# A change to a kernel

A Trainium2 kernel in raw Bass. Each change is traced through the code before it is run; then its result is given, and at the end why.

## The kernel

This version passes the check below. Parts that the changes do not touch are left out, as marked.

~~~python
import concourse.bass as bass
from concourse import mybir
from contextlib import ExitStack
def gnn_kernel(nc, a, out, stop_after=9):
    f32, bf16 = mybir.dt.float32, mybir.dt.bfloat16
    i32, u32, i16, u16 = mybir.dt.int32, mybir.dt.uint32, mybir.dt.int16, mybir.dt.uint16
    ALU, ACT, AX = mybir.AluOpType, mybir.ActivationFunctionType, mybir.AxisListType
    ds = bass.ds
    P = 128
    N, D = a["x"].shape
    E = a["src"].shape[0]
    NB = -(-N // P)
# ... lines 13 to 18 left out
    RW = D + H
    G = 8
    HALVES = 2
    TILES = -(-E // P)
    STEPS = -(-(TILES + NB - 1) // (G * HALVES)) * G * HALVES
    TILES = STEPS - NB + 1
    GROUPS = STEPS // G
    ROWS = TILES * P
    EP = 125
    EC = E // EP
    assert EP * EC == E and EC % (2 * G) == 0
    CH = -(-TILES // P)
    NO_KEY = 20000
# ... lines 32 to 38 left out
    list_d = [dram(f"edge_list{l}", [ROWS, 2], i32) for l in range(2)]
# ... lines 40 to 42 left out
    with ctx:
        def sb(name, shape, dt):
            return ctx.enter_context(nc.sbuf_tensor(name, shape, dt))
        def sem(name):
            return ctx.enter_context(nc.semaphore(name))
        X = sb("X", [P, NB, D], f32)
        TAB = sb("TAB", [P, NB, RW], f32)
        ACC = sb("ACC", [P, NB, RW], f32)
        U = sb("U", [P, 2, NB * RW], f32)
# ... lines 52 to 56 left out
        onehot = sb("onehot", [P, HALVES, G, P], f32)
        far = onehot[:, :, :, :].rearrange("p h g d -> p h (g d)").bitcast(bf16)
        ohT = sb("ohT", [P, G, P], bf16)
        other = [sb(f"other{l}", [P, STEPS], u16) for l in range(2)]
        rel_key = [sb(f"rel_key{l}", [P, STEPS + G], i16) for l in range(2)]
        block_of = [sb(f"block_of{l}", [1, STEPS + G], i32) for l in range(2)]
        idx_slot = sb("idx_slot", [P, HALVES, G], u32)
        rec_slot = sb("rec_slot", [EP, HALVES, G, 2], i32)
        first_tile = [sb(f"first_tile{l}", [1, NB], i32) for l in range(2)]
        dinv = sb("dinv", [P, NB], f32)
        stat = sb("stat", [P, 4, NB], f32)
        deg = sb("deg", [P, NB], f32)
# ... lines 69 to 72 left out
        T2s = U[:, 1, 0:NB * SPLIT * H].bitcast(bf16).rearrange("p (b s t) -> p b s t", s=SPLIT, t=2 * H)
        spread = U[:, 0, 0:G * H * P].rearrange("p (k h d) -> p k h d", h=H, d=P)
# ... lines 75 to 77 left out
        small = sb("small", [P, HALVES, G, H], f32)
        small2 = sb("small2", [P, HALVES, G, H], f32)
        tmax = sb("tmax", [P, G, H], f32)
        iota_row = sb("iota_row", [P, P], f32)
        ident = sb("ident", [P, P], f32)
        below = sb("below", [P, P], f32)
        ones = sb("ones", [P, P], f32)
        pad_rec = sb("pad_rec", [(ROWS - E) // 8, 8, 2], i32)
# ... lines 86 to 91 stand in the diff
        whh = sb("whh", [P, 3 * D], f32)
        vec_names = ["L0_gnn_b", "L1_gnn_b", "L2_gnn_b_in", "L2_gnn_b_out", "L3_gnn_b1", "L3_gnn_g1", "L3_gnn_beta1",
                     "L3_gnn_b2", "L3_gnn_g2", "L3_gnn_beta2", "L3_gnn_a1_src", "L3_gnn_a1_dst", "L3_gnn_a2_src",
                     "L3_gnn_a2_dst"]
# ... lines 96 to 102 left out
        stage, stageT = (onehot[:, :, :, :].rearrange("p h g d -> p (h g d)")[:, t * MG * D:(t + 1) * MG * D]
# ... lines 104 to 107 left out
        nn = sb("nn", [P, D], f32)
        gt = sb("gt", [P, D], f32)
        bn = ohT[:, :, :].rearrange("p g d -> p (g d)").bitcast(f32).rearrange("p (g d) -> p g d", d=P)
        PS = ctx.enter_context(nc.psum_tensor("PS", [P, 8, 512], f32))
# ... lines 112 to 118 stand in the diff
                     "weighted", "dve_chain", "var_ready", "sd_ready", "mm_src_ready", "stage_ready", "tr_done",
                     "stageT_ready", "mm_ready", "mm_used", "table_ready", "table_stored", "gru_src", "gru_stage",
                     "gru_tr", "gru_T", "gru_a", "gru_a2", "gru_a2T", "gru_aT", "gru_gates", "gru_rz", "gru_pre",
                     "gru_n", "gru_used", "bn_src", "bn_sum", "elu_src", "elu_exp", "self_logit", "self_w", "out_ready",
# ... lines 123 to 125 left out
        def need(eng, name, value):
            if not (isinstance(value, int) and value <= 0):
                eng.wait_ge(s[name], value)
        def pairs(eng, body, groups=GROUPS, peel_last=False):
            last = groups - HALVES if peel_last else groups
            for h in range(HALVES):
                body(h, h)
            with eng.Fori(HALVES, last - 1, HALVES) as g0:
                for h in range(HALVES):
                    body(g0 + h, h)
            for g in range(last, groups):
                body(g, g % HALVES)
# ... lines 138 to 154 left out
        ACCf = ACC[:, :, :].rearrange("p b f -> p (b f)")
        TABf = TAB[:, :, :].rearrange("p b f -> p (b f)")
        PSf = PS[:, :, :].rearrange("p b f -> p (b f)")
        src_i = ACCf[0:EP, 0:EC].bitcast(i32)
        dst_i = ACCf[0:EP, EC:2 * EC].bitcast(i32)
        key_block = ACCf[0:EP, 2 * EC:3 * EC]
        mask, scan, prod, pos = (U[0:EP, 0, t * EC:(t + 1) * EC] for t in range(4))
        rec = [TABf[0:EP, 2 * EC * l:2 * EC * (l + 1)].bitcast(i32).rearrange("p (j x) -> p j x", x=2) for l in range(2)]
        place = [onehot[0:EP, :, :, :].rearrange("p h g d -> p (h g d)")[:, 0:EC].bitcast(i32),
# ... lines 164 to 173 stand in the diff
            return PS[:, 6, 2 * H * SPLIT * k:2 * H * SPLIT * (k + 1)]
        @block.sync
        def _(sp):
# ... lines 177 to 182 stand in the diff
                sp.dma_start(vec[:, n, :], flat.partition_broadcast(P)).then_inc(s["vec_loaded"], 16)
            for n, name in enumerate(W_names):
                sp.dma_start(Wt[:, n, :], a[name]).then_inc(s["w_loaded"], 16)
            sp.dma_start(wih[:, :, :], a["L2_gnn_w_ih"].rearrange("(t p) n -> p t n", p=P)).then_inc(s["w_loaded"], 16)
            sp.dma_start(whh[:, :], a["L2_gnn_w_hh"]).then_inc(s["w_loaded"], 16)
            sp.dma_start(gru_b[:, 0, :], a["L2_gnn_b_ih"].rearrange("(o n) -> o n", o=1)).then_inc(s["w_loaded"], 16)
            sp.dma_start(gru_b[:, 1, :], a["L2_gnn_b_hh"].rearrange("(o n) -> o n", o=1)).then_inc(s["w_loaded"], 16)
            sp.wait_ge(s["pad_ready"], 3)
            sp.dma_start(X[:, 0:NB - 1, :], a["x"][0:(NB - 1) * P, :].rearrange("(b p) f -> p b f", p=P))\
              .then_inc(s["x_loaded"], 16)
            sp.dma_start(X[0:TAIL, NB - 1, :], a["x"][(NB - 1) * P:N, :]).then_inc(s["x_loaded"], 16)
            for l in range(2):
# ... lines 195 to 201 stand in the diff
                sp.dma_start(chunk[:, 0:CH - 1, :],
                             list_d[l][0:full, :].rearrange("(c q e) x -> q c (e x)", q=P, e=P))\
                  .then_inc(s["chunk_loaded"], 16)
                sp.dma_start(chunk[0:TILES - (CH - 1) * P, CH - 1, :],
                             list_d[l][full:ROWS, :].rearrange("(q e) x -> q (e x)", e=P))\
                  .then_inc(s["chunk_loaded"], 16)
            def spill_at(g):
                return spill_d[g] if isinstance(g, int) else spill_d[ds(g, 1), :, :].rearrange("g p r -> (g p) r")
            for n, (kind, l, t) in enumerate(PASSES):
                if t is not None and l == 0:
                    sp.wait_ge(s["table_ready"], t + 1)
                    sp.dma_start(table_d[t].rearrange("(b p) f -> p b f", p=P), TAB[:, :, :])\
                      .then_inc(s["table_stored"], 16)
                if kind == "max":
                    def store(g, h):
                        sp.wait_ge(landed_sem(n, h), landed(n, g, h))
# ... lines 218 to 220 left out
                if kind == "att":
                    for h in range(HALVES):
                        sp.wait_ge(s[f"spilled{h}"], 8 * max_base[n])
# ... lines 224 to 228 left out
            sp.wait_ge(s["w_loaded"], 16 * (len(W_names) + 4))
            sp.wait_ge(s["out_ready"], 1)
            sp.dma_start(out[0:(NB - 1) * P, :].rearrange("(b p) f -> p b f", p=P), X[:, 0:NB - 1, :])\
              .then_inc(s["out_stored"], 16)
            sp.dma_start(out[(NB - 1) * P:N, :], X[0:TAIL, NB - 1, :]).then_inc(s["out_stored"], 16)
            sp.wait_ge(s["out_stored"], 32)
        @block.gpsimd
        def _(pool):
            g_ = nc.gpsimd
            g_.memset(X[:, NB - 1, :], 0.0).then_inc(s["pad_ready"], 1)
            g_.memset(pad_rec[:, :, 0:1], NO_KEY).then_inc(s["pad_ready"], 1)
            g_.memset(pad_rec[:, :, 1:2], 0).then_inc(s["pad_ready"], 1)
            g_.iota(iota_row[:, :], pattern=[[1, P]], base=0, channel_multiplier=0,
                    allow_small_or_imprecise_dtypes=True).then_inc(s["const_ready"], 1)
            g_.memset(ones[:, :], 1.0).then_inc(s["const_ready"], 1)
            g_.memset(ident[:, :], 0.0).then_inc(s["const_ready"], 1)
            g_.memset(below[:, :], 0.0).then_inc(s["const_ready"], 1)
            pool.wait_ge(s["const_ready"], 4)
            g_.affine_select(out=ident[:, :], in_=ident[:, :], compare_op=ALU.not_equal, fill=1.0, base=0,
# ... lines 248 to 263 stand in the diff
                            out=list_d[l][:, :], out_offset=bass.IndirectOffsetOnAxis(ap=idx_slot[0:EP, h, k:k + 1], axis=0),
# ... lines 265 to 272 stand in the diff
                        pool.wait_ge(s["weights"], g + (att_base[n] + 1))
                        feats = rows[:, h, :, 0:D].rearrange("p g (h f) -> p g h f", f=FH)
                        g_.tensor_tensor(feats, feats, rows[:, h, :, D:RW].unsqueeze(3).broadcast_to([P, G, H, FH]),
                                         ALU.mult).then_inc(s["weighted"], 1)
                    pairs(pool, weigh)
                if t is None:
                    continue
                if n == FIRST_MAX:
                    for h in range(HALVES):
# ... lines 282 to 284 left out
                def gather(g, h, n=n, kind=kind, l=l, t=t):
                    if not (isinstance(g, int) and g + landed_base(n) < HALVES):
                        pool.wait_ge(landed_sem(n, h), (g - h) * (16 * G // 2) + 16 * G * (landed_base(n) // 2))
                        pool.sem_inc(s["pool_turn"])
                    g_.tensor_copy(idx_slot[:, h, :], other[l][:, ds(g * G, G)]).then_inc(s["idx_copied"], 1)
                    pool.wait_ge(s["idx_copied"], g + (gather_base[n] + 1))
                    pool.sem_inc(s["pool_turn"])
                    pool.wait_ge(s["groups_done"], g + (n * GROUPS - 1))
                    pool.sem_inc(s["pool_turn"])
                    if kind == "max" and not (isinstance(g, int) and g + max_base[n] < HALVES):
                        pool.wait_ge(s[f"spilled{h}"], (g - h) * 8 + 8 * max_base[n])
                        pool.sem_inc(s["pool_turn"])
# ... lines 297 to 302 left out
        def _(act):
# ... lines 304 to 310 left out
            def dense_copies(src):
# ... lines 312 to 314 left out
                with act.Fori(0, NMG, 1) as g:
                    c_.activation(stage[:, :, :], src[:, ds(g * MG, MG), 0:D], ACT.Copy).then_inc(s["stage_ready"], 1)
# ... lines 317 to 332 left out
            with act.Fori(0, NB, 1) as b:
                c_.activation(stage[:, 0, :], TAB[:, ds(b, 1), 0:D], ACT.Copy).then_inc(s["gru_stage"], 1)
                c_.activation(stage[:, 1, :], ACC[:, ds(b, 1), 0:D], ACT.Copy).then_inc(s["gru_stage"], 1)
                c_.activation(stage[:, 2, :], ACC2[:, ds(b, 1), 0:D], ACT.Copy).then_inc(s["gru_stage"], 1)
# ... lines 337 to 351 left out
            for j, n in enumerate(atts):
                dense_copies(UA)
                def spread_heads(g, h):
                    mb = max_base[n - 1]
                    act.wait_ge(s["onehot_ready"], g + ((n - 1) * GROUPS + 1))
                    act.wait_ge(landed_sem(n - 1, h), landed(n - 1, g, h))
                    for k in range(G):
                        if not (isinstance(g, int) and g + mb < 1):
                            act.wait_ge(s["max_ready"], g * G + ((mb - 1) * G + k + 1))
                        for hd in range(H - k % 2):
                            last = c_.activation(spread[:, k, hd, :], far[:, h, k * P:(k + 1) * P], ACT.Identity,
                                                 scale=FAR, bias=rows[:, h, k, D + hd:D + hd + 1])
                        last.then_inc(s["act_spread"], 1)
                pairs(act, spread_heads)
                def turn(g):
# ... lines 367 to 369 left out
                    c_.activation(ohT[:, :, :].rearrange("p k e -> p (k e)"), PSf[:, 6 * 512:6 * 512 + G * P], ACT.Copy)\
                      .then_inc(s["turn_copied"], 1)
                turn(0)
                def att(g, h):
                    act.wait_ge(s["logits"], g + (att_base[n] + 1))
                    c_.activation(rows[:, h, :, D:RW], small[:, h, :, :], ACT.Exp).then_inc(s["weights"], 1)
                    if not (isinstance(g, int) and g + 1 >= GROUPS):
                        turn(g + 1)
                pairs(act, att, peel_last=True)
# ... lines 379 to 381 left out
                act.wait_ge(s["elu_src"], j + 1)
                c_.activation(UB, UB, ACT.Exp).then_inc(s["elu_exp"], 1)
        @block.tensor
# ... lines 385 to 392 stand in the diff
            def turn_tables(l):
                for x in range(2):
                    pe.wait_ge(s["chunk_split"], 4 * l + 2 * x + 2)
                    for c in range(CH):
                        n = min(P, TILES - c * P)
                        last = t_.transpose(PSf[:, c * P:c * P + n], split[0:n, c, :], ident[0:n, 0:n])
                    last.then_inc(s["chunk_turned"], 1)
            mms = [0]
            def dense(weight):
# ... lines 402 to 405 left out
                with pe.Fori(0, NMG, 1) as g:
                    pe.wait_ge(s["stage_ready"], g + (NMG * n + 1))
                    for k in range(MG):
                        last = t_.transpose(PSf[:, k * P:(k + 1) * P], stage[:, k, :], ident[:, :])
                    last.then_inc(s["tr_done"], 1)
                    pe.wait_ge(s["stageT_ready"], g + (NMG * n + 1))
                    pe.wait_ge(s["mm_used"], g + (NMG * n + 1))
                    for k in range(MG):
                        last = t_.matmul(PSf[:, 1024 + k * P:1024 + (k + 1) * P], stageT[:, k, :], weight,
                                         start=True, stop=True)
                    last.then_inc(s["mm_ready"], 1)
            def psum_free(n, g):
                need(pe, "sums_used", n * GROUPS if isinstance(g, int) and g < HALVES else g + (n * GROUPS - 1))
            def sum_pass(n, kind, l):
                def body(g, h):
                    pe.wait_ge(s["onehot_ready"], g + (n * GROUPS + 1))
                    if kind == "agg":
                        pe.wait_ge(landed_sem(n, h), landed(n, g, h))
                    psum_free(n, g)
                    for k in range(G):
# ... lines 426 to 432 stand in the diff
            def max_pass(n):
                mb = max_base[n]
                def body(g, h):
                    if isinstance(g, int) and g == 0:
                        psum_free(n, g)
                    for k in range(G):
                        pe.wait_ge(s["act_spread"], g * G + (mb * G + k + 1))
                        if k % 2:
                            pe.wait_ge(s["dve_spread"], g * (G // 2) + (mb * (G // 2) + k // 2 + 1))
                        if not (isinstance(g, int) and g + mb < 1):
                            pe.wait_ge(s["max_used"], g * G + ((mb - 1) * G + k + 1))
                        for hd in range(H):
                            last = t_.transpose(PS[:, k, hd * P:(hd + 1) * P], spread[:, k, hd, :], ident[:, :])
                        last.then_inc(s["max_ready"], 1)
                    pe.wait_ge(s["max_ready"], g * G + (mb + 1) * G)
                    pe.sem_inc(s["groups_done"])
                pairs(pe, body)
            def att_pass(n):
                regs = [pe.alloc_register(f"pe_block{k}_{n}") for k in range(G)]
                def expand(g, h):
                    if isinstance(g, int) and g == 0:
                        psum_free(n, 0)
                    pe.wait_ge(s["onehot_ready"], g + (n * GROUPS + 1))
                    if not (isinstance(g, int) and g + att_base[n] < 1):
                        pe.wait_ge(s["logits"], g + att_base[n])
                    for k in range(G):
                        last = t_.transpose(PSf[:, 6 * 512 + k * P:6 * 512 + (k + 1) * P], onehot[:, h, k, :],
                                            ident[:, :])
                    last.then_inc(s["turned"], 1)
# ... lines 462 to 464 left out
                    for k in range(G):
                        last = t_.matmul(exp_slot(k), ohT[:, k, :], T2s[:, ds(blocks[k], 1), :, :].rearrange("p b s t -> p (b s t)"),
                                         start=True, stop=True)
                    last.then_inc(s["expanded"], 1)
                pe.wait_ge(s["t2_ready"], att_base[n] // GROUPS + 1)
                expand(0, 0)
                def body(g, h):
                    if not (isinstance(g, int) and g + 1 >= GROUPS):
                        expand(g + 1, 1 - h)
                    pe.wait_ge(s["weighted"], g + (att_base[n] + 1))
                    psum_free(n, g)
                    for k in range(G):
                        last = t_.matmul(agg_slot(h, k), onehot[:, h, k, :], rows[:, h, k, 0:RW], start=True, stop=True)
                    last.then_inc(s["groups_done"], 1)
# ... lines 479 to 502 left out
            with pe.Fori(0, NB, 1) as b:
                pe.wait_ge(s["gru_stage"], b * 3 + 3)
                for k in range(3):
                    last = t_.transpose(PS[:, 0, k * P:(k + 1) * P], stage[:, k, :], ident[:, :])
                last.then_inc(s["gru_tr"], 1)
# ... lines 508 to 512 left out
                for k in range(2):
                    last = t_.transpose(PS[:, 2, k * P:(k + 1) * P], a2[:, k, :], ident[:, :])
                last.then_inc(s["gru_a2T"], 1)
# ... lines 516 to 532 left out
        def _(dve):
            v_ = nc.vector
            chained = [0]
            def link(ins):
                chained[0] += 1
                ins.then_inc(s["dve_chain"], 1)
                dve.wait_ge(s["dve_chain"], chained[0])
            def looped(i, per):
                count = [0]
                start = chained[0]
                def link_in(ins, ahead=0):
                    count[0] += 1
                    assert count[0] <= per
                    ins.then_inc(s["dve_chain"], 1)
# ... lines 547 to 558 stand in the diff
                                        accum_out=cnt[0:EP, 0, ds(b, 1)]))
# ... lines 560 to 566 stand in the diff
                link(v_.tensor_tensor(start, upto, total, ALU.subtract))
                link(v_.tensor_copy(cnt_i[0:1, :], start[0:1, :]))
                link(v_.tensor_scalar(first_tile[l][:, :], cnt_i[0:1, :], 7, None, ALU.arith_shift_right))
                link(v_.tensor_tensor(start, start, PS[0:EP, 1, 0:NB], ALU.add))
                with dve.Fori(0, NB, 1) as b:
                    lk = looped(b, 4)
                    lk(v_.tensor_scalar(mask, key_block, iota_row[0:EP, ds(b, 1)], None, ALU.is_equal))
                    lk(v_.tensor_tensor_scan(scan, mask, mask, cnt[0:EP, 3, ds(b, 1)], ALU.add, ALU.max))
                    lk(v_.tensor_tensor(prod, mask, scan, ALU.mult))
                    lk(v_.tensor_tensor(pos, pos, prod, ALU.add))
# ... lines 577 to 616 stand in the diff
            def over_features(st):
                return st.unsqueeze(2).broadcast_to([P, NB, D])
            def sqrt_by_act():
                tick["var"] += 1
                dve.sem_inc(s["var_ready"])
                dve.wait_ge(s["sd_ready"], tick["var"])
            def norm_relu(dst):
                var, mean = stat[:, 0, :], stat[:, 1, :]
                link(v_.tensor_reduce(mean, X[:, :, :], AX.X, ALU.add))
                link(v_.tensor_scalar(mean, mean, 1.0 / D, None, ALU.mult))
                link(v_.tensor_tensor(dst, X[:, :, :], over_features(mean), ALU.subtract))
                link(v_.tensor_tensor(UB, dst, dst, ALU.mult))
                link(v_.tensor_reduce(var, UB, AX.X, ALU.add))
# ... lines 630 to 632 left out
                link(v_.scalar_tensor_tensor(dst, dst, 0.0, over_features(mean), ALU.max, ALU.mult))
            def dense_results(take):
                n = tick["mm"]
                tick["mm"] += 1
                dve.sem_inc(s["mm_src_ready"])
                with dve.Fori(0, NMG, 1) as g:
                    dve.wait_ge(s["mm_ready"], g + (NMG * n + 1))
                    take(PSf[:, 1024:1024 + MG * D].rearrange("p (k f) -> p k f", f=D), ds(g * MG, MG))\
                        .then_inc(s["mm_used"], 1)
                dve.wait_ge(s["mm_used"], NMG * (n + 1) + 1)
            regs = [dve.alloc_register(f"dve_block{k}") for k in range(G)]
            def blocks_of(l, g):
# ... lines 645 to 654 stand in the diff
            def add_sums(n, l, g, h, accs, lk):
                dve.wait_ge(s["groups_done"], g + (n * GROUPS + 1))
                for k, b in enumerate(blocks_of(l, g)):
                    acc = accs[k % len(accs)]
                    at = (slice(None), ds(b, 1)) + (slice(None),) * (len(acc.shape) - 2)
# ... lines 660 to 678 stand in the diff
                    for k in range(1, G, 2):
                        v_.tensor_scalar(spread[:, k, H - 1, :], far[:, h, k * P:(k + 1) * P], FAR,
                                         rows[:, h, k, RW - 1:RW], ALU.mult, ALU.add).then_inc(s["dve_spread"], 1)
                    for k in range(G):
                        dve.wait_ge(s["max_ready"], g * G + (max_base[n] * G + k + 1))
                        v_.tensor_reduce(tmax[:, k, :], PS[:, k, :].rearrange("p (h e) -> p h e", e=P), AX.X, ALU.max)\
                          .then_inc(s["max_used"], 1)
                    lk = looped(g, G)
                    dve.wait_ge(s["max_used"], g * G + (max_base[n] + 1) * G)
                    for k, b in enumerate(blocks):
                        m = M[:, k % 2, ds(b, 1), :]
                        lk(v_.tensor_tensor(m, m, tmax[:, k, :].unsqueeze(1), ALU.max), ahead=0 if k == G - 1 else 1)
                    dve.sem_inc(s["sums_used"])
                pairs(dve, body, peel_last=True)
                chained[0] += GROUPS * G
# ... lines 694 to 701 left out
            def att_pass(n):
                PER = 4 + G
                make_onehot(n, 0, 0, 0)
                def body(g, h):
                    first = looped(g, PER)
                    dve.wait_ge(s["expanded"], g + (att_base[n] + 1))
                    first(v_.tensor_reduce(terms[:, :, :], PS[:, 6, 0:2 * H * G * SPLIT]
                                           .rearrange("p (g s t) -> p g t s", s=SPLIT, t=2 * H), AX.X, ALU.add))
                    dve.wait_ge(s[f"reload{h}"], reloaded(n, g, h))
                    first(v_.tensor_tensor(small[:, h, :, :], rows[:, h, :, D:RW], terms[:, :, 0:H], ALU.add))
                    first(v_.scalar_tensor_tensor(small2[:, h, :, :], small[:, h, :, :], SLOPE, small[:, h, :, :],
                                                  ALU.mult, ALU.max))
                    first(v_.tensor_tensor(small[:, h, :, :], small2[:, h, :, :], terms[:, :, H:2 * H], ALU.subtract))
                    dve.sem_inc(s["logits"])
                    if not (isinstance(g, int) and g + 1 >= GROUPS):
                        make_onehot(n, 0, g + 1, 1 - h)
                    if isinstance(g, int) and g == 0:
                        dve.sem_inc(s["dve_chain"], G)
                    else:
                        add_sums(n, 0, g - 1, 1 - h, (ACC[:, :, :], ACC_ODD), first)
                pairs(dve, body, peel_last=True)
                chained[0] += GROUPS * PER + G
                start = chained[0] - G
                count = [0]
                def last(ins, ahead=0):
                    count[0] += 1
                    ins.then_inc(s["dve_chain"], 1)
                    dve.wait_ge(s["dve_chain"], start + count[0] - ahead)
                add_sums(n, 0, GROUPS - 1, (GROUPS - 1) % HALVES, (ACC[:, :, :], ACC_ODD), last)
                link(v_.tensor_tensor(ACC[:, :, :], ACC[:, :, :], ACC_ODD, ALU.add))
# ... lines 732 to 746 stand in the diff
            if stop_after < 1:
                link(v_.tensor_tensor(X[:, :, :], UA, over_features(deg[:, :]), ALU.add))
                return finish()
            link(v_.tensor_scalar(dinv[:, :], deg[:, :], 1.0, None, ALU.add))
# ... lines 751 to 766 stand in the diff
            link(v_.scalar_tensor_tensor(X[:, :, :], UA, 0.0, X[:, :, :], ALU.max, ALU.add))
            if stop_after < 2:
                return finish()
            norm_relu(TAB[:, :, 0:D])
            dve.sem_inc(s["table_ready"])
            link(v_.memset(ACC[:, :, :], 0.0))
            sum_pass(2, 0, ACC[:, :, :])
            link(v_.tensor_tensor(UA, ACC[:, :, 0:D], TAB[:, :, 0:D], ALU.add))
            dense_results(lambda ps, blk: v_.tensor_tensor(X[:, blk, :], X[:, blk, :], ps, ALU.add))
            link(v_.tensor_tensor(X[:, :, :], X[:, :, :], over_nodes(V("L1_gnn_b")), ALU.add))
# ... lines 777 to 779 left out
            dve.sem_inc(s["table_ready"])
            link(v_.memset(ACC[:, :, :], 0.0))
# ... lines 782 to 792 left out
            dve.sem_inc(s["gru_src"])
            with dve.Fori(0, NB, 1) as b:
                lk = looped(b, 8)
# ... lines 796 to 799 left out
                dve.sem_inc(s["gru_a2"])
# ... lines 801 to 803 left out
                dve.sem_inc(s["gru_pre"])
# ... lines 805 to 814 left out
            for j in range(layers):
# ... lines 816 to 820 left out
                dve.sem_inc(s["table_ready"])
# ... lines 822 to 834 left out
                dve.sem_inc(s["t2_ready"])
# ... lines 836 to 839 left out
                dve.sem_inc(s["self_logit"])
# ... lines 841 to 849 left out
                dve.sem_inc(s["bn_src"])
# ... lines 851 to 855 left out
                dve.sem_inc(s["bn_src"])
# ... lines 857 to 865 left out
                dve.sem_inc(s["elu_src"])
# ... lines 867 to 891 left out
~~~

## The check

Each version is built for the chip and then run in the instruction-level simulator with its race detector on. The run must end, and the outputs must be finite and agree with the reference within bounds. A version can fail by a data race, a semaphore race, a deadlock, NaN or inf, wrong values, a read of memory that it has not written, or a refusal by the build. The simulator fills memory that was never written with NaN and refuses most reads of bytes that still belong to an earlier tile.

## Change 1, to the kernel above

~~~diff
--- before.py
+++ after.py
@@ -86,6 +86,11 @@
         step_cnt = sb("step_cnt", [P, 2], f32)
         cnt = sb("cnt", [P, 4, NB], f32)
         cnt_i = sb("cnt_i", [P, NB], i32)
+        ones16 = sb("ones16", [P, 1], bf16)
+        next_key = sb("next_key", [EP, 2], i32)
+        next_block = sb("next_block", [EP, 1], f32)
+        falls = sb("falls", [EP, 2], f32)
+        unsorted = sb("unsorted", [1, 1], i32)
         W_names = ["L0_gnn_W", "L1_gnn_W", "L2_gnn_W_in", "L2_gnn_W_out", "L3_gnn_W1", "L3_gnn_W2"]
         Wt = sb("Wt", [P, len(W_names), D], f32)
         wih = sb("wih", [P, 2, 3 * D], f32)
@@ -112,7 +117,8 @@
         s = {}
         for name in ["edges_loaded", "vec_loaded", "w_loaded", "x_loaded", "const_ready", "pad_ready", "pad_stored",
                      "counts_ready", "prefix_ready", "placed0", "placed1", "rec_copied", "rec_landed0", "rec_landed1",
-                     "rec_issued", "scattered", "chunk_loaded", "chunk_split", "chunk_turned", "chunk_free",
+                     "rec_issued", "listed0", "listed1", "next_loaded", "order_ready",
+                     "order_summed", "unsorted_known", "rec_stored", "table_chain", "chunk_loaded", "chunk_split", "chunk_turned", "chunk_free",
                      "tables_ready", "idx_copied", "pool_turn", "rows_landed0", "rows_landed1", "rows_landed2", "rows_landed3",
                      "onehot_ready", "groups_done", "sums_used", "far_ready", "max_ready", "max_used", "spilled0",
                      "spilled1", "reload0", "reload1", "turned", "turn_copied", "act_spread", "dve_spread", "expanded", "logits", "weights",
@@ -164,10 +170,15 @@
                  rows[0:EP, :, :, :].rearrange("p h g r -> p (h g r)")[:, 0:EC].bitcast(i32)]
         chunk = ACCf[:, 0:CH * 2 * P].bitcast(i32).rearrange("p (c r) -> p c r", r=2 * P)
         split = ACCf[:, CH * 2 * P:CH * 3 * P].rearrange("p (c e) -> p c e", e=P)
-        tile_tab = U[:, 1, 0:2 * TILES]
-        step_tab = U[:, 1, 2 * TILES:2 * TILES + STEPS + TILES]
-        block_row = U[0:1, 0, 0:STEPS + TILES]
-        zero_row = U[0:1, 0, STEPS + TILES:STEPS + 2 * TILES]
+        tabs = U[:, :, :].rearrange("p t f -> p (t f)").bitcast(i16)
+        key_tab, other_tab = (tabs[:, x * 2 * TILES:(x + 1) * 2 * TILES] for x in range(2))
+        key_step, other_step, block_row = (tabs[:, 4 * TILES + x * (STEPS + TILES):4 * TILES + (x + 1) * (STEPS + TILES)]
+                                           for x in range(3))
+        block_row = block_row[0:1, :]
+        zero_row = tabs[0:1, 4 * TILES + 3 * (STEPS + TILES):5 * TILES + 3 * (STEPS + TILES)]
+        step_sum = U[:, 1, 0:STEPS]
+        step_upto = U[:, 1, STEPS:2 * STEPS + 1]
+        block_upto = U[:, 1, 2 * STEPS + 2:2 * STEPS + 3 + NB]
         def agg_slot(h, k):
             return PS[:, 3 * h + k // PER_BANK, (k % PER_BANK) * RW:(k % PER_BANK) * RW + RW]
         def exp_slot(k):
@@ -177,6 +188,8 @@
             for t, name in ((0, "src"), (1, "dst")):
                 sp.dma_start((src_i, dst_i)[t],
                              a[name].rearrange("(p j) -> p j", p=EP)).then_inc(s["edges_loaded"], 16)
+            sp.dma_start(next_key[0:EP - 1, 0:1], a["dst"].rearrange("(p j) -> p j", p=EP)[1:EP, 0:1])\
+              .then_inc(s["next_loaded"], 16)
             for n, name in enumerate(vec_names):
                 v = a[name]
                 flat = v if len(v.shape) == 1 else v.rearrange("h f -> (h f)")
@@ -195,7 +208,7 @@
                 sp.dma_start(list_d[l][E:ROWS, :].rearrange("(p j) x -> p j x", j=8), pad_rec[:, :, :])\
                   .then_inc(s["pad_stored"], 16)
             for l in range(2):
-                sp.wait_ge(s["scattered"], l + 1)
+                sp.wait_ge(s[f"listed{l}"], 1)
                 sp.wait_ge(s["pad_stored"], 32)
                 sp.wait_ge(s["chunk_free"], l + 1)
                 full = (CH - 1) * P * P
@@ -248,16 +261,23 @@
                              pattern=[[-1, P]], channel_multiplier=1).then_inc(s["const_ready"], 1)
             g_.affine_select(out=below[:, :], in_=below[:, :], compare_op=ALU.is_ge, fill=1.0, base=0,
                              pattern=[[-1, P]], channel_multiplier=1).then_inc(s["const_ready"], 1)
-            for l in range(2):
+            pool.wait_ge(s["placed0"], 2)
+            pool.wait_ge(s["unsorted_known"], 1)
+            breaks = pool.value_load(unsorted[0:1, 0:1], min_val=0, max_val=E)
+            with pool.If(breaks == 0):
+                g_.dma_start(list_d[0][0:E, :].rearrange("(p j) x -> p j x", p=EP), rec[0]).then_inc(s["rec_stored"], 16)
+                pool.wait_ge(s["rec_stored"], 16)
+                pool.sem_inc(s["listed0"])
+            def scatter_list(l, before):
                 pool.wait_ge(s[f"placed{l}"], 3)
-                def scatter(g, h, l=l):
+                def scatter(g, h):
                     n_col = EC // G
-                    if not (isinstance(g, int) and g + l * n_col < HALVES):
-                        pool.wait_ge(s[f"rec_landed{h}"], (g - h) * 64 + l * n_col * 64)
+                    if not (isinstance(g, int) and g + before * n_col < HALVES):
+                        pool.wait_ge(s[f"rec_landed{h}"], (g - h) * 64 + before * n_col * 64)
                         pool.sem_inc(s["pool_turn"])
                     g_.tensor_copy(rec_slot[:, h, :, :], rec[l][:, ds(g * G, G), :]).then_inc(s["rec_copied"], 1)
                     g_.tensor_copy(idx_slot[0:EP, h, :], place[l][:, ds(g * G, G)]).then_inc(s["rec_copied"], 1)
-                    pool.wait_ge(s["rec_copied"], g * 2 + (2 + l * n_col * 2))
+                    pool.wait_ge(s["rec_copied"], g * 2 + (2 + before * n_col * 2))
                     pool.sem_inc(s["pool_turn"])
                     for k in range(G):
                         g_.indirect_dma_start(
@@ -265,8 +285,11 @@
                             in_=rec_slot[:, h, k, :], in_offset=None).then_inc(s[f"rec_landed{h}"], 16)
                 pairs(pool, scatter, EC // G)
                 for h in range(HALVES):
-                    pool.wait_ge(s[f"rec_landed{h}"], 64 * (EC // G) * (l + 1))
-                pool.sem_inc(s["scattered"])
+                    pool.wait_ge(s[f"rec_landed{h}"], 64 * (EC // G) * (before + 1))
+                pool.sem_inc(s[f"listed{l}"])
+            scatter_list(1, 0)
+            with pool.If(breaks != 0):
+                scatter_list(0, 1)
             for n, (kind, l, t) in enumerate(PASSES):
                 if kind == "att":
                     def weigh(g, h, n=n):
@@ -385,8 +408,11 @@
         def _(pe):
             t_ = nc.tensor
             pe.wait_ge(s["const_ready"], 6)
-            for l in range(2):
-                pe.wait_ge(s["counts_ready"], l + 1)
+            pe.wait_ge(s["order_ready"], 1)
+            t_.matmul(PS[0:EP, 2, 0:2], ones[0:EP, 0:EP], falls[:, :], start=True, stop=True)\
+              .then_inc(s["order_summed"], 1)
+            for turn in range(2):
+                pe.wait_ge(s["counts_ready"], turn + 1)
                 t_.matmul(PS[0:EP, 0, 0:NB], ones[0:EP, 0:EP], cnt[0:EP, 0, :], start=True, stop=True)
                 t_.matmul(PS[0:EP, 1, 0:NB], below[0:EP, 0:EP], cnt[0:EP, 0, :], start=True, stop=True)\
                   .then_inc(s["prefix_ready"], 1)
@@ -426,7 +452,7 @@
                         if kind == "agg":
                             last = t_.matmul(agg_slot(h, k), onehot[:, h, k, :], rows[:, h, k, 0:RW], start=True, stop=True)
                         else:
-                            last = t_.matmul(agg_slot(h, k)[:, 0:1], onehot[:, h, k, :], ones[:, 0:1],
+                            last = t_.matmul(PS[:, 3 * h, k:k + 1], far[:, h, k * P:(k + 1) * P], ones16[:, :],
                                              start=True, stop=True)
                     last.then_inc(s["groups_done"], 1)
                 pairs(pe, body)
@@ -547,12 +573,26 @@
                     need(dve, "dve_chain", i * per + (start + count[0] - ahead))
                 return link_in
             tick = dict(placed=0, var=0, mm=0, table=0)
-            def place_list(l, key, oth):
+            def block_of_keys(key):
                 turn_i = mask.bitcast(i32)
                 link(v_.tensor_scalar(turn_i, key, 7, None, ALU.arith_shift_right))
                 link(v_.tensor_copy(key_block, turn_i))
+            def records(l, key, oth):
                 v_.tensor_copy(rec[l][:, :, 0], key).then_inc(s[f"placed{l}"], 1)
                 v_.tensor_copy(rec[l][:, :, 1], oth).then_inc(s[f"placed{l}"], 1)
+            def check_order():
+                dve.wait_ge(s["next_loaded"], 16)
+                link(v_.memset(falls[:, :], 0.0))
+                link(v_.tensor_tensor(mask[:, 0:EC - 1], key_block[:, 0:EC - 1], key_block[:, 1:EC], ALU.is_gt))
+                link(v_.tensor_reduce(falls[:, 0:1], mask[:, 0:EC - 1], AX.X, ALU.add))
+                link(v_.tensor_scalar(next_key[0:EP - 1, 1:2], next_key[0:EP - 1, 0:1], 7, None, ALU.arith_shift_right))
+                link(v_.tensor_copy(next_block[0:EP - 1, :], next_key[0:EP - 1, 1:2]))
+                link(v_.tensor_tensor(falls[0:EP - 1, 1:2], key_block[0:EP - 1, EC - 1:EC], next_block[0:EP - 1, :],
+                                      ALU.is_gt))
+                dve.sem_inc(s["order_ready"])
+                dve.wait_ge(s["order_summed"], 1)
+                v_.tensor_reduce(unsorted[:, :], PS[0:1, 2, 0:2], AX.X, ALU.add).then_inc(s["unsorted_known"], 1)
+            def place_list(l, turn):
                 with dve.Fori(0, NB, 1) as b:
                     lk = looped(b, 1)
                     lk(v_.tensor_scalar(mask, key_block, iota_row[0:EP, ds(b, 1)], 0.0, ALU.is_equal, ALU.add,
@@ -560,7 +600,7 @@
                 chained[0] += NB
                 link(v_.memset(pos, -1.0))
                 dve.sem_inc(s["counts_ready"])
-                dve.wait_ge(s["prefix_ready"], l + 1)
+                dve.wait_ge(s["prefix_ready"], turn + 1)
                 total, upto, start = (cnt[0:EP, t, :] for t in (1, 2, 3))
                 link(v_.tensor_copy(total, PS[0:EP, 0, 0:NB]))
                 link(v_.tensor_tensor_scan(upto, total, total, 0.0, ALU.add, ALU.max))
@@ -577,40 +617,37 @@
                 chained[0] += 4 * NB
                 v_.tensor_copy(place[l], pos).then_inc(s[f"placed{l}"], 1)
                 dve.wait_ge(s[f"placed{l}"], 3)
-            def step_tables(l):
-                link(v_.memset(zero_row, 0.0))
-                link(v_.memset(step_cnt[:, 0:2], 0.0))
+            def tile_tables(l):
                 dve.wait_ge(s["chunk_loaded"], 32 * (l + 1))
                 tail = TILES - (CH - 1) * P
-                for x in range(2):
+                for x, tab in ((0, key_tab), (1, other_tab)):
                     v_.tensor_copy(split[:, 0:CH - 1, :],
                                    chunk[:, 0:CH - 1, :].rearrange("p c (e x) -> p c e x", x=2)[:, :, :, x])\
                       .then_inc(s["chunk_split"], 1)
                     v_.tensor_copy(split[0:tail, CH - 1, :],
                                    chunk[0:tail, CH - 1, :].rearrange("p (e x) -> p e x", x=2)[:, :, x])\
                       .then_inc(s["chunk_split"], 1)
-                    link(v_.memset(tile_tab[:, TILES:2 * TILES], 0.0 if x else float(NO_KEY)))
+                    link(v_.memset(tab[:, TILES:2 * TILES], 0 if x else NO_KEY))
                     dve.wait_ge(s["chunk_turned"], 2 * l + x + 1)
-                    link(v_.tensor_copy(tile_tab[:, 0:TILES], PSf[:, 0:TILES]))
-                    with dve.Fori(0, NB, 1) as b:
-                        lk = looped(b, 1 if x else 4)
-                        t0 = dve.value_load(first_tile[l][0:1, ds(b, 1)], min_val=0, max_val=TILES - 1)
-                        if x == 0:
-                            lk(v_.tensor_scalar(step_tab[:, ds(t0 + b, TILES)], tile_tab[:, ds(t0, TILES)],
-                                                step_cnt[:, 0:1], None, ALU.add))
-                            lk(v_.tensor_scalar(block_row[:, ds(t0 + b, TILES)], zero_row, step_cnt[0:1, 1:2], None,
-                                                ALU.add))
-                            lk(v_.tensor_scalar(step_cnt[:, 0:1], step_cnt[:, 0:1], -float(P), None, ALU.add))
-                            lk(v_.tensor_scalar(step_cnt[:, 1:2], step_cnt[:, 1:2], 1.0, None, ALU.add))
-                        else:
-                            lk(v_.tensor_scalar(step_tab[:, ds(t0 + b, TILES)], tile_tab[:, ds(t0, TILES)],
-                                                0.0, None, ALU.add))
-                    chained[0] += NB * (1 if x else 4)
-                    if x == 0:
-                        link(v_.tensor_copy(rel_key[l][:, 0:STEPS], step_tab[:, 0:STEPS]))
-                        link(v_.tensor_copy(block_of[l][:, 0:STEPS], block_row[:, 0:STEPS]))
-                    else:
-                        link(v_.tensor_copy(other[l][:, :], step_tab[:, 0:STEPS]))
+                    link(v_.tensor_copy(tab[:, 0:TILES], PSf[:, 0:TILES]))
+                link(v_.memset(zero_row, 0))
+                link(v_.memset(step_cnt[:, 0:2], 0.0))
+            def step_tables_of_block(l, b):
+                def lk(i, ins):
+                    ins.then_inc(s["table_chain"], 1)
+                    dve.wait_ge(s["table_chain"], b * 5 + (NB * 5 * l + i))
+                t0 = dve.value_load(first_tile[l][0:1, ds(b, 1)], min_val=0, max_val=TILES - 1)
+                lk(1, v_.tensor_scalar(key_step[:, ds(t0 + b, TILES)], key_tab[:, ds(t0, TILES)],
+                                       step_cnt[:, 0:1], None, ALU.add))
+                lk(2, v_.tensor_scalar(other_step[:, ds(t0 + b, TILES)], other_tab[:, ds(t0, TILES)],
+                                       0.0, None, ALU.add))
+                lk(3, v_.tensor_scalar(block_row[:, ds(t0 + b, TILES)], zero_row, step_cnt[0:1, 1:2], None, ALU.add))
+                lk(4, v_.tensor_scalar(step_cnt[:, 0:1], step_cnt[:, 0:1], -float(P), None, ALU.add))
+                lk(5, v_.tensor_scalar(step_cnt[:, 1:2], step_cnt[:, 1:2], 1.0, None, ALU.add))
+            def finish_tables(l):
+                link(v_.tensor_copy(rel_key[l][:, 0:STEPS], key_step[:, 0:STEPS]))
+                link(v_.tensor_copy(other[l][:, :], other_step[:, 0:STEPS]))
+                link(v_.tensor_copy(block_of[l][:, 0:STEPS], block_row[:, 0:STEPS]))
                 dve.sem_inc(s["tables_ready"])
             def over_nodes(v):
                 return v.unsqueeze(1).broadcast_to([P, NB, D])
@@ -645,10 +682,9 @@
                 dve.sem_inc(s["dve_turn"])
                 dve.load(regs, block_of[l][0:1, ds(g * G, G)])
                 return [dve.snap(r, min_val=0, max_val=NB - 1) for r in regs]
-            def make_onehot(n, l, g, h, op=ALU.is_equal):
+            def make_onehot(n, l, g, h, op=ALU.is_equal, ring16=False):
                 need(dve, "groups_done", n * GROUPS + g - 1 if isinstance(g, int) else g + (n * GROUPS - 1))
-                out = onehot[:, h, :, :] if op == ALU.is_equal else \
-                    far[:, h, 0:G * P].rearrange("p (g d) -> p g d", d=P)
+                out = far[:, h, 0:G * P].rearrange("p (g d) -> p g d", d=P) if ring16 else onehot[:, h, :, :]
                 v_.tensor_tensor(out, iota_row[:, :].unsqueeze(1).broadcast_to([P, G, P]),
                                  rel_key[l][:, ds(g * G, G)].unsqueeze(2).broadcast_to([P, G, P]), op)\
                   .then_inc(s["onehot_ready"], 1)
@@ -660,19 +696,50 @@
                     term = agg_slot(h, k)[:, 0:1] if len(acc.shape) == 2 else agg_slot(h, k).unsqueeze(1)
                     lk(v_.tensor_tensor(acc[at], acc[at], term, ALU.add), ahead=0 if k == G - 1 else len(accs) - 1)
                 dve.sem_inc(s["sums_used"])
-            def sum_pass(n, l, *accs):
+            def degree_pass(n, l):
+                make_onehot(n, l, 0, 0, ring16=True)
+                def body(g, h):
+                    if not (isinstance(g, int) and g + 1 >= GROUPS):
+                        make_onehot(n, l, g + 1, 1 - h, ring16=True)
+                    dve.wait_ge(s["groups_done"], g + (n * GROUPS + 1))
+                    v_.tensor_copy(step_sum[:, ds(g * G, G)], PS[:, 3 * h, 0:G]).then_inc(s["sums_used"], 1)
+                pairs(dve, body, peel_last=True)
+                link(v_.memset(step_upto[:, 0:1], 0.0))
+                dve.wait_ge(s["sums_used"], (n + 1) * GROUPS)
+                link(v_.tensor_tensor_scan(step_upto[:, 1:], step_sum, step_sum, 0.0, ALU.add, ALU.max))
+                link(v_.tensor_copy(block_upto[:, NB:NB + 1], step_upto[:, STEPS:STEPS + 1]))
+                with dve.Fori(0, NB, 1) as b:
+                    lk = looped(b, 1)
+                    t0 = dve.value_load(first_tile[l][0:1, ds(b, 1)], min_val=0, max_val=TILES - 1)
+                    lk(v_.tensor_copy(block_upto[:, ds(b, 1)], step_upto[:, ds(t0 + b, 1)]))
+                chained[0] += NB
+                link(v_.tensor_tensor(deg[:, :], block_upto[:, 1:NB + 1], block_upto[:, 0:NB], ALU.subtract))
+            def sum_pass(n, l, *accs, beside=None):
                 make_onehot(n, l, 0, 0)
                 def body(g, h):
                     if not (isinstance(g, int) and g + 1 >= GROUPS):
                         make_onehot(n, l, g + 1, 1 - h)
                     add_sums(n, l, g, h, accs, looped(g, G))
-                pairs(dve, body, peel_last=True)
+                if beside is None:
+                    pairs(dve, body, peel_last=True)
+                else:
+                    for h in range(HALVES):
+                        body(h, h)
+                    with dve.Fori(0, NB, 1) as b:
+                        for h in range(HALVES):
+                            body(b * HALVES + (HALVES + h), h)
+                        beside(b)
+                    with dve.Fori(HALVES * (NB + 1), GROUPS - HALVES - 1, HALVES) as g0:
+                        for h in range(HALVES):
+                            body(g0 + h, h)
+                    for h in range(HALVES):
+                        body(GROUPS - HALVES + h, h)
                 chained[0] += GROUPS * G
             def max_pass(n):
-                make_onehot(n, 0, 0, 0, ALU.not_equal)
+                make_onehot(n, 0, 0, 0, ALU.not_equal, ring16=True)
                 def body(g, h):
                     if not (isinstance(g, int) and g + 1 >= GROUPS):
-                        make_onehot(n, 0, g + 1, 1 - h, ALU.not_equal)
+                        make_onehot(n, 0, g + 1, 1 - h, ALU.not_equal, ring16=True)
                     blocks = blocks_of(0, g)
                     dve.wait_ge(landed_sem(n, h), landed(n, g, h))
                     dve.wait_ge(s["onehot_ready"], g + (n * GROUPS + 1))
@@ -732,15 +799,24 @@
             dve.wait_ge(s["const_ready"], 6)
             dve.wait_ge(s["edges_loaded"], 32)
             dve.sem_inc(s["mm_used"])
-            place_list(0, dst_i, src_i)
-            place_list(1, src_i, dst_i)
+            link(v_.memset(ones16[:, :], 1.0))
+            block_of_keys(dst_i)
+            records(0, dst_i, src_i)
+            check_order()
+            block_of_keys(src_i)
+            records(1, src_i, dst_i)
+            place_list(1, 0)
+            block_of_keys(dst_i)
+            place_list(0, 1)
             dve.sem_inc(s["chunk_free"])
-            step_tables(0)
+            tile_tables(0)
             dve.sem_inc(s["chunk_free"])
+            with dve.Fori(0, NB, 1) as b:
+                step_tables_of_block(0, b)
+            finish_tables(0)
             dve.wait_ge(s["x_loaded"], 32)
             norm_relu(UA)
-            link(v_.memset(deg[:, :], 0.0))
-            sum_pass(0, 0, deg[:, :])
+            degree_pass(0, 0)
             dve.wait_ge(s["vec_loaded"], 16 * len(vec_names))
             def finish():
                 dve.sem_inc(s["out_ready"])
@@ -751,16 +827,17 @@
             sqrt_by_act()
             link(v_.reciprocal(stat[:, 2, :], dinv[:, :]))
             link(v_.tensor_copy(dinv[:, :], stat[:, 2, :]))
-            dve.wait_ge(s["scattered"], 2)
+            dve.wait_ge(s["listed1"], 1)
             link(v_.memset(TAB[:, :, D:RW], 1.0))
             def scaled(ps, blk):
                 return v_.tensor_tensor(TAB[:, blk, 0:D], ps, dinv[:, blk].unsqueeze(2).broadcast_to([P, MG, D]),
                                         ALU.mult)
             dense_results(scaled)
             dve.sem_inc(s["table_ready"])
-            step_tables(1)
+            tile_tables(1)
             link(v_.memset(ACC[:, :, :], 0.0))
-            sum_pass(1, 0, ACC[:, :, :])
+            sum_pass(1, 0, ACC[:, :, :], beside=lambda b: step_tables_of_block(1, b))
+            finish_tables(1)
             link(v_.tensor_tensor(UA, ACC[:, :, 0:D], TAB[:, :, 0:D], ALU.add))
             link(v_.tensor_tensor(UA, UA, over_features(dinv[:, :]), ALU.mult))
             link(v_.tensor_tensor(UA, UA, over_nodes(V("L0_gnn_b")), ALU.add))
~~~

### Trace

1. The diff in order.
   - New tiles: `ones16` (bf16), `next_key`, `next_block`, `falls`, `unsorted`.
   - Semaphores: `scattered` goes. `listed0/1`, `next_loaded`, `order_ready`, `order_summed`, `unsorted_known`, `rec_stored` and `table_chain` come.
   - Tables in `U` become int16 views (`tabs`), and `step_sum`, `step_upto`, `block_upto` sit in `U[:, 1]`.
   - SP: a load of `next_key`; the chunk loads wait on `listed{l}`.
   - Pool: list 0 is either one plain DMA or a scatter under an `If`; list 1 is scattered first.
   - PE: an order matmul into bank 2; degree matmuls in bf16 into banks 0 and 3.
   - DVE: `check_order`, `place_list(l, turn)`, split table building, `degree_pass`, and `sum_pass(..., beside=)`.

2. Views in `U`. `tabs` has 4·NB·RW int16 elements. The old code needed 3·TILES+STEPS floats in one half. The new code needs 4T+3(S+T)+T = 8T+3S int16, below 4·(3T+S), so it fits. A write at `ds(t0 + b, TILES)` ends at most at (T-1)+(NB-1)+T = S+T-1, inside S+T. `zero_row` holds exactly T elements. Keys up to `NO_KEY` 20000, node ids and block numbers all fit int16.

3. Order check. `falls` is memset whole, so row EP-1 of column 1 is 0 and not NaN. `next_key[0:EP-1, 0:1]` is loaded and `next_loaded` >= 16 is waited before the shift reads it; row 124 is never read. PE waits `order_ready` 1, and DVE waits `order_summed` before reading `PS[0:1, 2, 0:2]`. That reduce is a legal PSUM read with a 4-byte SBUF output. Pool waits `unsorted_known` 1 before `value_load`. Every byte has a writer.

4. Could Pool read `rec[0]` early? `records` gives two increments of `placed0`; the third comes only in `place_list(0, 1)`, later on the same engine. The Trainium skill's PSUM page says the VectorE queue is strict FIFO, so value 2 means both record copies are done. The unsorted branch goes on to wait 3 inside `scatter_list`, which covers `place[0]`.

5. Scatter counts. For list 1, `before`=0: g=0,1 skip the wait; g=2 waits (2-0)·64 = 128 = eight DMAs of 16. The end wait is 64·EC/G per half. For list 0 under the `If`, `before`=1: g=0 waits n_col·64, which is list 1's whole total, and `rec_copied` continues at n_col·2+2. Exactly one branch increments `listed0`. Neither semaphore is waited on afterwards with a count that depends on the branch.

6. Do DVE writes overtake Pool's reads? `rec` lies in TAB, `place[0]` in onehot, `place[1]` in rows. The sorted DMA is waited through `rec_stored` 16, then `listed0`, then SP's chunk load, then `chunk_loaded` 32, all before DVE touches onehot in `degree_pass`. List 1 may still be scattering then, but the degree pass touches U, onehot, PSUM and `deg`. TAB is first overwritten after `dve.wait_ge(s["listed1"], 1)`. List 0 finished earlier, through `chunk_loaded`. Closed by those two chains.

7. Place order on PE and DVE. `place_list(1, 0)` waits `prefix_ready` 1 and `place_list(0, 1)` waits 2, matching PE's `turn` loop. ACC holds src, dst and `key_block` until the first `chunk_free`, which follows both. SP loads list 0, then list 1, needing `chunk_free` 1 and 2. The second increment follows `tile_tables(0)`, where `chunk_turned` has already proved the chunk was split. No cycle: Pool's list 1 needs `placed0` 2, the order check, in the sorted branch the end of list 0's store (`rec_stored` 16), and `placed1`.

8. Table chain. Each block makes 5 increments. For l=0, b=0 it waits 1..5; b=NB-1 ends at 5·NB. For l=1 it starts at 5·NB+1. Every instruction is waited on at once, so the same-engine read of `step_cnt` after its write is ordered, which the Trainium skill's VectorE page demands. The chain does not touch `dve_chain`, so `looped(g, G)` keeps its counts.

9. Degree pass. `far[:, h, 0:G*P]` is in half h of onehot and matches PE's `far[:, h, k*P:(k+1)*P]`; `ones16` is memset and linked before. Eight matmuls each start at a separate column of bank 3h. A `start` clears bits and not data, per the Trainium skill's PSUM page, and nothing accumulates. Group 2 rewrites bank 0 after `sums_used` 1, the completed copy of group 0, while group 1 lives in bank 3. No collision.

10. Degree values. `step_upto[i]` sums the steps before i. Block b runs from t0_b+b to t0_{b+1}+b, so the difference of consecutive `block_upto` entries is right, and entry NB takes index STEPS. The scan is add then max with nonnegative data, hence a plain prefix sum. `dve.wait_ge(s["sums_used"], (n + 1) * GROUPS)` with n=0 covers all the unlinked copies. `UA` must survive to the dense step; its definition is left out, but the earlier tables were built before `norm_relu(UA)`, and only the second half of U is written after it now.

11. `beside` loop. Groups 0,1; then 2+2b+h up to 2·NB+1; then a `Fori` from 2(NB+1); then the last two. This covers each group once only if GROUPS >= 2·NB+4. N and E come from `setup_inputs`, which is left out. With 16 edges per node, for example N=5000 and E=80000: NB=40, T=625, STEPS=672, GROUPS=84 = 2·40+4, and the middle loop has bounds (82, 81), with no group left for it. The sum 2+80+2 equals 84. For smaller graphs the count could break; the sizes are not printed, so this stays a risk and not a finding.

12. Moving the list 1 tables later. `tile_tables(1)` copies PSUM before `make_onehot(1, 0, 0, 0)` signals PE, so the agg banks are free, and chunk in ACC is read before ACC's memset. UA is rewritten only after `finish_tables(1)`. Passes 1 and 2 use list 0, so `other[1]` is read later. Pool's gather of pass n also waits `groups_done` n·GROUPS-1, which keeps a list 1 gather behind pass 1.

13. Weighing. No printed line shows an unordered access, an unmet wait or an unwritten read. The riskiest new access is the overwriting of TAB while Pool may scatter list 1, closed by the `listed1` wait. What remains open is the group count against NB and a possibly empty loop. The forecast is that the version passes.

Verdict before the run: it passes the check (chance of passing: 77 in 100).

### Result

The version was refused by the build.

~~~text
ValueError: Your last dimension for in_dst_dram ap.ap=[[1600, 124]] isn't contiguous! This results in O(n) DMAs for 1 element each. Fix or silence with `dma_start(..., allow_slow_non_contiguous=True)` or `with nc.allow_non_contiguous_dma(reason=...)`, which add [1, 1] padding
  line 967, in kernel: gnn_kernel(nc, aps, out)
  line 186, in gnn_kernel: @block.sync
  line 191, in _: sp.dma_start(next_key[0:EP - 1, 0:1], a["dst"].rearrange("(p j) -> p j", p=EP)[1:EP, 0:1])\
~~~

## Trying a fix

The build refuses the new SP load into `next_key[0:EP - 1, 0:1]`. With `dst` viewed as `(p j) -> p j`, the slice `[1:EP, 0:1]` takes one key from each row. Its count is EP - 1 = 124 and its step is EC = 1600, so the printed source pattern `[[1600, 124]]` has no contiguous last dimension. Step 3 of the trace checked when the load lands, not its shape. The repair has to give the source a last dimension of step 1 without silencing the check. Reading two adjacent keys per row does so. `next_key` already has two columns, and column 1 is scratch that the shift overwrites after `next_loaded`, so no new tile is needed. The other printed loads end in contiguous runs.

~~~diff
--- before.py
+++ after.py
@@ -189,5 +189,5 @@
                 sp.dma_start((src_i, dst_i)[t],
                              a[name].rearrange("(p j) -> p j", p=EP)).then_inc(s["edges_loaded"], 16)
-            sp.dma_start(next_key[0:EP - 1, 0:1], a["dst"].rearrange("(p j) -> p j", p=EP)[1:EP, 0:1])\
+            sp.dma_start(next_key[0:EP - 1, :], a["dst"].rearrange("(p j) -> p j", p=EP)[1:EP, 0:2])\
               .then_inc(s["next_loaded"], 16)
             for n, name in enumerate(vec_names):
~~~

The source becomes 124 rows of two adjacent keys, which has a contiguous last dimension. Column 0 keeps the first key of the next row. DVE waits for `next_loaded` 16 before the shift replaces column 1, so the wider write adds no race, and the increment stays 16. No space is added. The build stopped early, so the branches on Pool, the int16 tables and the `beside` loop remain untested and could hide a second fault. Passing is likelier than not. Chance of passing: 72 in 100.

The patched version was refused by the build.

~~~text
ValueError: Not accumulating in float32! This might be a precision bug. Fix or silence `with nc.allow_low_precision(reason=...):`
  line 967, in kernel: gnn_kernel(nc, aps, out)
  line 558, in gnn_kernel: @block.vector
  line 805, in _: check_order()
  line 594, in check_order: v_.tensor_reduce(unsorted[:, :], PS[0:1, 2, 0:2], AX.X, ALU.add).then_inc(s["unsorted_known"], 1)
~~~

### A second try, on top of the first

The run shows that the first fault is gone: the build now passes the `next_key` load on SP and refuses a fault that it hid, in `check_order`. There the reduce with `ALU.add` reads `PS[0:1, 2, 0:2]` and writes `unsorted`, which change 1 declares as `[1, 1]` of i32 for Pool's `value_load`. The sum is therefore not accumulated in float32. The repair needs a float32 cell for the sum and a separate conversion to i32, which carries `unsorted_known`. `falls[0:1, 0:1]` is such a cell: PE's matmul was its only reader, and DVE has waited for `order_summed` 1. The sum is at most 200000 comparisons, exact in fp32. The other printed reduces and scans of the change write f32 tiles: `falls`, `step_upto` and `cnt`.

~~~diff
--- before.py
+++ after.py
@@ -592,5 +592,6 @@
                 dve.sem_inc(s["order_ready"])
                 dve.wait_ge(s["order_summed"], 1)
-                v_.tensor_reduce(unsorted[:, :], PS[0:1, 2, 0:2], AX.X, ALU.add).then_inc(s["unsorted_known"], 1)
+                link(v_.tensor_reduce(falls[0:1, 0:1], PS[0:1, 2, 0:2], AX.X, ALU.add))
+                v_.tensor_copy(unsorted[:, :], falls[0:1, 0:1]).then_inc(s["unsorted_known"], 1)
             def place_list(l, turn):
                 with dve.Fori(0, NB, 1) as b:
~~~

The reduce now adds in float32, and `link` makes the copy wait for it before reading `falls`. The copy raises `unsorted_known` once, so Pool's wait for 1 stands. `link` also counts one more step in `chained`, outside any loop, so later waits shift with it. Overwriting `falls` is ordered behind PE's matmul. The branches on Pool and the int16 table writes have still not been run, and they are the main risk left. Chance of passing: 73 in 100.

The patched version passed the check.

The run confirms that both refusals are gone and that the changed kernel meets the check; the patched version was not run on a chip. The patch meets both rules: the load has a contiguous last dimension and the sum is kept in float32. In effect it mostly quiets the two checks. The first try said that it would not silence the check, but the load still makes one short run per row, 124 in all, each now two keys long instead of one. The cost that the message warns of therefore stays. The sum was safe in either form, because VectorE computes in fp32 inside and the total is far below 2^24. The patch gives up no part of the change, at the price of one unneeded key per row and one more linked DVE instruction. Adding the columns of `falls` in float32 before PE's matmul, and copying the one summed column to `unsorted`, should also meet the second rule.

## Why change 1 failed

Two rules decide the case, and both come from the messages. In a raw Bass kernel such as this one, a DMA pattern whose last dimension is not contiguous is refused unless the call or a surrounding `with` permits it. The message gives the cost behind it, transfers of one element each. The second rule is that an adding reduce is refused where its output is not float32, unless a surrounding `with nc.allow_low_precision(...)` permits it. Before the change, the edge loads took whole rows, and neither the one-column load nor the integer reduce existed.

On a chip. The build refuses this version, so no program exists and nothing reaches a chip.

The trace in hindsight. Step 3 missed both faults. It says "`next_key[0:EP-1, 0:1]` is loaded and `next_loaded` >= 16 is waited before the shift reads it" and ends with "Every byte has a writer". Both statements hold, but they cover only who writes the bytes and when. The step never wrote out the source pattern. The assert `EC % (2 * G) == 0` with `G = 8` makes `EC` at least 16, so the row step could not be 1 whatever the input sizes.

The same step calls the reduce into `unsorted` "a legal PSUM read with a 4-byte SBUF output", and the build refused that reduce. The step checked the size of the output element and not its dtype. The tile's declaration, `unsorted = sb("unsorted", [1, 1], i32)`, shows that the sum would not be kept in float32.

Step 11 had to leave the sizes open. The first message's step of 1600, taken in elements, gives 125 × 1600 = 200000 edges. Step 13 inherits step 3's gaps in saying that only the group count and a possibly empty loop remained open. The patched version passed with those loop bounds as they were.

To carry over. When a change adds a DMA that takes one column of a row-split DRAM tensor, write out its step and count pairs with the size-1 dimension dropped, and check that the last step is 1 or that the call or a surrounding `with` explicitly allows otherwise. When it adds a summing reduce, check that the output tile's dtype is float32 or that lower precision is explicitly allowed. Where an integer is needed, a separate copy can convert the float32 sum.
